# A change to a kernel

A Trainium2 kernel in raw Bass. Each change is traced through the code before it is run; then its result is given, and at the end why.

## The inputs

From the reference program:

~~~python
kernel_name = 'mk_flamingo_gated_d4_seqx_r8_39d388'
~~~

The reference program's inputs, by name, type and shape:

~~~text
x: float32 [32, 64, 128]
ctx_768: float32 [32, 64, 96]
g_xattn: float32 [4]
g_ffn: float32 [4]
L0_xattn_Wq: float32 [128, 128]
L0_xattn_bq: float32 [128]
L0_xattn_Wk: float32 [96, 128]
L0_xattn_bk: float32 [128]
L0_xattn_Wv: float32 [96, 128]
L0_xattn_bv: float32 [128]
L0_ffn_w_gate: float32 [512, 128]
L0_ffn_w_up: float32 [512, 128]
L0_ffn_w_down: float32 [128, 512]
L1_xattn_ln1_g: float32 [128]
L1_xattn_ln1_b: float32 [128]
L1_xattn_ln2_g: float32 [96]
L1_xattn_ln2_b: float32 [96]
L1_xattn_Wq: float32 [128, 128]
L1_xattn_bq: float32 [128]
L1_xattn_Wk: float32 [96, 128]
L1_xattn_bk: float32 [128]
L1_xattn_Wv: float32 [96, 128]
L1_xattn_bv: float32 [128]
L1_xattn_Wo: float32 [128, 128]
L1_xattn_bo: float32 [128]
L1_ffn_gate_w: float32 [16, 128]
L1_ffn_w1: float32 [16, 128, 128]
L1_ffn_w2: float32 [16, 128, 128]
L1_ffn_shared_gu: float32 [256, 128]
L1_ffn_shared_down: float32 [128, 128]
L2_xattn_Wq: float32 [128, 128]
L2_xattn_Wk: float32 [96, 128]
L2_xattn_Wv: float32 [96, 128]
L2_xattn_Wo: float32 [128, 128]
L2_xattn_bo: float32 [128]
L2_ffn_w_gate: float32 [128, 8]
L2_ffn_w1: float32 [8, 128, 256]
L2_ffn_w3: float32 [8, 128, 256]
L2_ffn_w2: float32 [8, 256, 128]
L3_xattn_w_q: float32 [128, 128]
L3_xattn_b_q: float32 [128]
L3_xattn_w_k: float32 [96, 128]
L3_xattn_b_k: float32 [128]
L3_xattn_w_v: float32 [96, 128]
L3_xattn_b_v: float32 [128]
L3_xattn_w_o: float32 [128, 128]
L3_xattn_b_o: float32 [128]
L3_ffn_Wg: float32 [8, 128]
L3_ffn_W1: float32 [8, 352, 128]
L3_ffn_W2: float32 [8, 352, 128]
L3_ffn_W3: float32 [8, 128, 352]
~~~

## The kernel

This version passes the check below. Parts that the changes do not touch are left out, as marked.

~~~python
from contextlib import ExitStack
import numpy as np
import concourse.bass as bass
from concourse import mybir
F32 = mybir.dt.float32
BF16 = mybir.dt.bfloat16
F32R = mybir.dt.float32r
U32 = mybir.dt.uint32
I32 = mybir.dt.int32
ALU = mybir.AluOpType
ACT = mybir.ActivationFunctionType
AX = mybir.AxisListType
P = 128
SEQS, LEN, DIM = 32, 64, 128
CTX = 96
TILES = SEQS * LEN // P
GROUPS = TILES // 4
EPS = 1e-5
HEADS, HEAD = 16, 8
INNER = 512
ROUND = 1.5 * 2.0 ** 23
FAR = -1.0e30
HIGH_BITS = 0xFFFFF000
ATT_DEPTH = 8
QFF_DEPTH = 6
C_IDENT, C_HEAD, C_VALUE, C_SEQ, C_IOTA, C_END = 0, 128, 132, 260, 388, 404
def constants():
    c = np.zeros((P, C_END), np.float32)
    row = np.arange(P)
    c[:, C_IDENT:C_HEAD] = np.eye(P)
    c[:, C_HEAD:C_VALUE] = (row[:, None] // HEAD) % 4 == np.arange(4)[None, :]
    c[:, C_VALUE:C_SEQ] = (row[:, None] // LEN) == (row[None, :] // HEAD) % 2
    c[:, C_SEQ:C_IOTA] = np.where(row[:, None] // LEN == row[None, :] // LEN, 0.0, FAR)
    c[:, C_IOTA:C_END] = np.arange(16)[None, :]
    return c
class Tile:
    def __init__(self, pair, r, least_pair):
        self.t = pair * 2 + r
        self.par = r % 2
        self.half = pair + r // 2
        self.least = least_pair * 2 + r
def tile_steps(eng, body, depth):
    def steps(pair, least, ends):
        for r in range(2):
            def at(d, r=r):
                tile = Tile(pair, r - d, least)
                if ends and not 0 <= tile.t < TILES:
                    return None
                return tile
            body(at)
    first = (depth + 3) // 2
    for pair in range(first):
        steps(pair, pair, True)
    with eng.Fori(first, TILES // 2) as pair:
        steps(pair, first, False)
    for pair in range(TILES // 2, (TILES + depth + 1) // 2):
        steps(pair, pair, True)
def build(nc, a, out, stop_after=8):
    with ExitStack() as ctx:
        def sb(name, shape, dt=F32):
            return ctx.enter_context(nc.sbuf_tensor(name, shape, dt))
        def sem(name):
            return ctx.enter_context(nc.semaphore(name))
# ... lines 64 to 66 left out
        head_mask = const[:, C_HEAD:C_VALUE]
        value_mask = const[:, C_VALUE:C_SEQ]
        seq_mask = const[:, C_SEQ:C_IOTA]
        iota = const[:, C_IOTA:C_END]
        ident16 = sb("ident16", [P, P], BF16)
        ones = sb("ones", [P, P])
        gates = sb("gates", [P, 8])
        att_w = sb("att_w", [P, 4, 4, P])
        att_col = sb("att_col", [P, 4, 2])
# ... lines 76 to 89 left out
        xnn = sb("xnn", [P, 2, P])
        inT = sb("inT", [P, 2, 2, P])
        ctx2 = sb("ctx2", [P, 2, 2, 2, LEN])
        qT = sb("qT", [P, 2, P])
        qz = sb("qz", [P, 2, 4, P])
        kT = sb("kT", [P, 2, P])
        kx = sb("kx", [P, 2, 2, 4, LEN])
        vx = sb("vx", [P, TILES, 2, 8, 18])
        top = sb("top", [P, 2, HEADS])
        prob = sb("prob", [P, 2, HEADS * LEN])
# ... lines 100 to 103 left out
        on = sb("on", [P, 2, P])
        oT = sb("oT", [P, 2, P])
        bias_row = sb("bias_row", [P, P])
        value_col = sb("value_col", [P, 4])
# ... lines 108 to 128 left out
        xT = sb("xT", [P, TILES, P])
        v1 = xT
        gate_nat = sb("gate_nat", [16, 2, P])
        gate_w = sb("gate_w", [P, 3, 16])
# ... lines 133 to 153 left out
        ps = ctx.enter_context(nc.psum_tensor("ps", [P, 8, 512], F32))
# ... lines 155 to 158 left out
        p_qk = ps[:, 6, 0:256]
        p_v = ps[:, 7, 0:256]
        p_y = ps[:, 7, 0:P]
        setup_loaded, later_loaded = sem("setup_loaded"), sem("later_loaded")
        x_loaded, ctx_all_loaded, q_loaded = sem("x_loaded"), sem("ctx_all_loaded"), sem("q_loaded")
# ... lines 164 to 172 left out
        xnn_ready = sem("xnn_ready")
        row_done, row_copied, x_biased = sem("row_done"), sem("row_copied"), sem("x_biased")
        x_stats, ctx_stats, moe_stats = sem("x_stats"), sem("ctx_stats"), sem("moe_stats")
        in_turned, in_copied = sem("in_turned"), sem("in_copied")
        qk_projected, v_projected = sem("qk_projected"), sem("v_projected")
        qk_copied, v_copied = sem("qk_copied"), sem("v_copied")
        scored, top_ready, centered, exped = sem("scored"), sem("top_ready"), sem("centered"), sem("exped")
        p_turned, p_copied_act, p_copied_dve = sem("p_turned"), sem("p_copied_act"), sem("p_copied_dve")
        attended, sum_inverted, normed = sem("attended"), sem("sum_inverted"), sem("normed")
        o_turned, o_copied, y_done = sem("o_turned"), sem("o_copied"), sem("y_done")
        x_done = sem("x_done")
        qw_step, qw_rounded, qw_turned, qw_copied = sem("qw_step"), sem("qw_rounded"), sem("qw_turned"), sem("qw_copied")
        q_gu_ready, hs_top, hs_floor, q_stats = sem("q_gu_ready"), sem("hs_top"), sem("hs_floor"), sem("q_stats")
# ... lines 186 to 205 left out
            def __init__(self, layer, experts, shared, pieces, turned):
                self.layer, self.experts, self.shared = layer, experts, shared
                self.pieces, self.turned = pieces, turned
                self.passes = experts + shared
                self.units = 4 * len(pieces)
        MOES = {1: Moe(1, 16, 1, [(0, 128)], True),
                2: Moe(2, 8, 0, [(0, 128), (128, 128)], False),
                3: Moe(3, 8, 0, [(0, 128), (128, 128), (256, 96)], True)}
        base_units, base_passes, base_turned, base_loads = {}, {}, {}, {}
        u = p_ = tn = 0
        for L, m in MOES.items():
# ... lines 217 to 220 left out
        LOADS = {1: 2, 2: 3, 3: 7}
        def loads_of(L, n):
            return 3 if L == 1 and n == 0 else LOADS[L]
        for par in range(2):
            c = 0
# ... lines 226 to 228 left out
        def loads_until(L, n, half):
            extra = 1 if L == 1 and n.par == 0 else 0
            return (half + 1) * LOADS[L] + base_loads[L, n.par] + extra
        def x_ready(eng, sub, tile=None):
            if sub == 0:
                return
            L = (sub - 1) // 2
            if sub % 2 == 0 and L >= 1:
                eng.wait_ge(moe_used, 4 * (base_passes[L] + MOES[L].passes))
            else:
                base = {1: 0, 2: 16, 3: 32, 5: 48, 7: 64}[sub]
                eng.wait_ge(x_done, base + (TILES if tile is None else tile.t + 1))
        xn_base = {0: 0, 4: 16, 6: 32}
        x_done_base = {0: 0, 1: 16, 2: 32, 4: 48, 6: 64}
        class Att:
            def __init__(self, L):
                self.L, self.sub, self.base = L, 2 * L, 16 * L
                self.multi = L >= 2
                self.mbase = 16 * (L - 2)
                self.obase = 16 * (L - 1)
                self.scale = [1.0, P ** -0.5, HEAD ** -0.5, HEAD ** -0.5][L]
                self.p_oT, self.p_y, self.p_qk = (p_oT, p_y, p_qk) if self.multi else (ps[:, 1, 0:P], ps[:, 2, 0:P], ps[:, 3, 0:256])
        ATT = [Att(L) for L in range(4)]
        def free_again(eng, s, base, tile, lag, per=1):
            if base + per * (tile.least - lag + 1) > 0:
                eng.wait_ge(s, base + per * (tile.t - lag + 1))
        def att_sync(sp, A):
            def body(at):
                if (i := at(0)) is not None:
                    free_again(sp, in_turned, A.base, i, 2)
                    sp.dma_start(ctx_nat[:, i.par, 0:CTX], ctx_d[i.t]).then_inc(ctx_loaded[i.par], 16)
            tile_steps(sp, body, 0)
        def att_pool(pool, A):
            def body(at):
                if (i := at(0)) is not None:
                    free_again(pool, in_turned, A.base, i, 2)
                    pool.tensor_copy(ctx_nat[:, i.par, 0:CTX], ctx_all[:, i.t, :]).then_inc(ctx_placed, 1)
            tile_steps(pool, body, 0)
        def att_vector(dve, A):
            x_ready(dve, A.sub)
            if A.L == 0:
                qff_scales(dve)
                dve.wait_ge(ctx_all_loaded, 16)
            else:
                if A.L == 1:
                    dve.wait_ge(q_stats, TILES)
                else:
                    dve.wait_ge(moe_stats, 4 * (A.L - 1))
                norm_roots(dve, 0)
            dve.wait_ge(row_done, A.L + 1)
            dve.tensor_scalar(bias_row[:, :], ps[:, 7, 0:P], gates[:, A.L:A.L + 1], None, ALU.mult).then_inc(row_copied, 1)
            dve.wait_ge(row_copied, A.L + 1)
            if A.L == 1:
                second = moments[:, 2, :, 1]
                linked_ln(dve, dve.tensor_tensor(second, moments[:, 0, :, 1], rstd[:, 0, :], ALU.mult))
                linked_ln(dve, dve.tensor_tensor(second, second, rstd[:, 0, :], ALU.mult))
                norm_roots(dve, 2)
                linked_ln(dve, dve.tensor_tensor(rstd[:, 2, :], rstd[:, 2, :], rstd[:, 0, :], ALU.mult))
            def body(at):
                if A.multi and (i := at(5)) is not None:
                    dve.wait_ge(p_turned, A.base + i.t + 1)
                    free_again(dve, attended, A.base, i, 2)
                    dve.tensor_copy(probT[:, i.par, 4:8, :], ps[:, 5, :].rearrange("p (m q) -> p m q", q=P)).then_inc(p_copied_dve, 1)
                if A.L >= 1 and (i := at(7)) is not None:
                    dve.wait_ge(y_done, A.obase + i.t + 1)
                    dve.wait_ge(x_biased, A.base + i.t + 1)
                    dve.scalar_tensor_tensor(x[:, i.t, :], A.p_y, gates[:, A.L:A.L + 1], x[:, i.t, :],
                                             ALU.mult, ALU.add).then_inc(x_done, 1)
                if (i := at(0)) is not None:
                    free_again(dve, in_turned, A.base, i, 2)
                    if A.L != 1:
                        norm_tile(dve, A.sub, i)
                    else:
                        r = i.par
                        dve.tensor_scalar(xnn[:, r, :], x[:, i.t, :], moments[:, 0, i.t, 0:1], rstd[:, 2, bass.ds(i.t, 1)],
                                          ALU.subtract, ALU.mult)
                        dve.tensor_scalar(ctx_norm[:, r, 0:CTX], ctx_all[:, i.t, :], moments[:, 1, i.t, 0:1],
                                          rstd[:, 1, bass.ds(i.t, 1)], ALU.subtract, ALU.mult).then_inc(xnn_ready, 1)
                if (i := at(4)) is not None:
                    r = i.par
                    dve.wait_ge(scored, A.base + i.t + 1)
                    free_again(dve, p_turned, A.base, i, 2)
                    if A.multi:
                        sc = p_score.rearrange("p g (n k) -> p g n k", k=LEN)
                        tp = top[:, r, :].rearrange("p (g n) -> p g n", g=4)
                        dve.tensor_reduce(tp, sc, AX.X, ALU.max).then_inc(top_ready, 1)
                        dve.wait_ge(top_ready, A.base + i.t + 1)
                        dve.tensor_tensor(prob[:, r, :].rearrange("p (g n k) -> p g n k", g=4, k=LEN), sc,
                                          tp.unsqueeze(3).broadcast_to([P, 4, 4, LEN]), ALU.subtract).then_inc(centered, 1)
                    else:
                        dve.scalar_tensor_tensor(prob[:, r, 0:P], ps[:, 0, 0:P], A.scale, seq_mask, ALU.mult, ALU.add).then_inc(top_ready, 1)
                        dve.wait_ge(top_ready, A.base + i.t + 1)
                        dve.tensor_reduce(top[:, r, 0:1], prob[:, r, 0:P], AX.X, ALU.max, negate=True).then_inc(centered, 1)
                if (i := at(5)) is not None:
                    r = i.par
                    dve.wait_ge(attended, A.base + i.t + 1)
                    if A.multi:
                        for b in range(2):
                            rows = slice(LEN * b, LEN * b + LEN)
                            last = dve.reciprocal(rinv[rows, r, :].rearrange("p (m j) -> p m j", j=2), p_o[rows, :, b, 16:18])
                        last.then_inc(sum_inverted, 1)
                        free_again(dve, o_turned, A.obase, i, 2)
                        dve.wait_ge(sum_inverted, A.base + i.t + 1)
                        for b in range(2):
                            rows = slice(LEN * b, LEN * b + LEN)
                            last = dve.tensor_tensor(on[rows, r, :].rearrange("p (m j e) -> p m j e", j=2, e=HEAD),
                                                     p_o[rows, :, b, 0:16].rearrange("p m (j e) -> p m j e", j=2),
                                                     rinv[rows, r, :].rearrange("p (m j) -> p m j", j=2).unsqueeze(3)
                                                     .broadcast_to([LEN, 8, 2, HEAD]), ALU.mult)
                        last.then_inc(normed, 1)
                    else:
                        dve.reciprocal(rinv[:, r, 0:1], rsum[:, r, 0:1]).then_inc(sum_inverted, 1)
                        dve.wait_ge(sum_inverted, A.base + i.t + 1)
                        if A.L == 0:
                            dve.tensor_scalar(rgate[:, r:r + 1], rinv[:, r, 0:1], gates[:, 0:1], None, ALU.mult).then_inc(normed, 1)
                            dve.wait_ge(normed, A.base + i.t + 1)
                            dve.wait_ge(x_biased, A.base + i.t + 1)
                            dve.scalar_tensor_tensor(x[:, i.t, :], ps[:, 5, 0:P], rgate[:, r:r + 1], x[:, i.t, :],
                                                     ALU.mult, ALU.add).then_inc(x_done, 1)
                        else:
                            free_again(dve, o_turned, A.obase, i, 2)
                            dve.tensor_scalar(on[:, r, :], ps[:, 5, 0:P], rinv[:, r, 0:1], None, ALU.mult).then_inc(normed, 1)
                if (i := at(2)) is not None:
                    r = i.par
                    dve.wait_ge(v_projected, A.base + i.t + 1)
                    if A.multi:
                        for b in range(2):
                            last = dve.tensor_tensor(vx[:, i.t, b, :, 0:16], p_v[:, P * b:P * b + P].rearrange("p (m c) -> p m c", c=16),
                                                     value_mask.rearrange("p (m c) -> p m c", c=16), ALU.mult)
                        last.then_inc(v_copied, 1)
                    else:
                        dve.tensor_copy(v1[:, i.t, :], p_v[:, 0:P]).then_inc(v_copied, 1)
                if (i := at(2)) is not None:
                    dve.wait_ge(in_turned, A.base + i.t + 1)
                    dve.tensor_tensor(x[:, i.t, :], x[:, i.t, :], bias_row[:, :], ALU.add).then_inc(x_biased, 1)
                if A.L == 0 and (i := at(0)) is not None:
                    dve.bn_stats(stats[:, 1, i.t, :], ctx_all[:, i.t, :]).then_inc(ctx_stats, 1)
                if (i := at(8)) is not None:
                    dve.wait_ge(x_done, x_done_base[A.sub] + i.t + 1)
                    tile_stats(dve, i, A.base)
            tile_steps(dve, body, ATT_DEPTH)
        ln_links = [0]
        def linked_ln(dve, ins):
            ln_links[0] += 1
            ins.then_inc(ln_link, 1)
            dve.wait_ge(ln_link, ln_links[0])
        def tile_stats(dve, i, base):
            dve.bn_stats(stats[:, 0, i.t, :], x[:, i.t, :]).then_inc(x_stats, 1)
        def all_stats(dve, src):
            for t in range(TILES):
                ins = dve.bn_stats(stats[:, 0, t, :], src[:, t, :])
            linked_ln(dve, ins)
        def norm_roots(dve, first, last=None):
            last = first if last is None else last
            def linked(ins):
                linked_ln(dve, ins)
            for n in range(first, min(last, 1) + 1):
                for t in range(TILES):
                    ins = dve.bn_aggr(moments[:, n, t, :], stats[:, n, t, :])
            if first < 2:
                linked(ins)
            some = slice(first, last + 1)
            root, var, half, guess = rstd[:, some, :], nr_a[:, some, :], nr_t[:, some, :], nr_i[:, some, :]
            linked(dve.tensor_scalar(var, moments[:, some, :, 1], EPS, None, ALU.add))
            linked(dve.tensor_scalar(guess, var.bitcast(I32), 1, None, ALU.arith_shift_right))
            linked(dve.tensor_scalar(root.bitcast(I32), guess, -1.0, float(0x5F3759DF), ALU.mult, ALU.add))
            for _ in range(3):
                linked(dve.tensor_tensor(half, var, root, ALU.mult))
                linked(dve.scalar_tensor_tensor(half, half, -0.5, root, ALU.mult, ALU.mult))
                linked(dve.scalar_tensor_tensor(root, half, 1.5, root, ALU.add, ALU.mult))
        def norm_tile(dve, sub, i):
            dve.tensor_scalar(xn[:, i.par, :], x[:, i.t, :], moments[:, 0, i.t, 0:1], rstd[:, 0, bass.ds(i.t, 1)],
                              ALU.subtract, ALU.mult).then_inc(xn_ready, 1)
        def att_scalar(act, A):
            def body(at):
                if (i := at(5)) is not None:
                    act.wait_ge(p_turned, A.base + i.t + 1)
                    free_again(act, attended, A.base, i, 2)
                    if A.multi:
                        act.copy(probT[:, i.par, 0:4, :], ps[:, 4, :].rearrange("p (m q) -> p m q", q=P)).then_inc(p_copied_act, 1)
                    else:
                        act.copy(probT[:, i.par, 0, :], ps[:, 4, 0:P]).then_inc(p_copied_act, 1)
                if (i := at(1)) is not None:
                    r = i.par
                    act.wait_ge(in_turned, A.base + i.t + 1)
                    free_again(act, v_projected, A.base, i, 2)
                    if A.L == 1:
                        act.activation(inT[:, r, 0, :], p_in[:, 0:P], ACT.Identity, bias=ln_col[:, 1:2], scale=ln_col[:, 0:1])
                        act.activation(inT[:, r, 1, :], p_in[:, P:2 * P], ACT.Identity, bias=ln_col[:, 3:4],
                                       scale=ln_col[:, 2:3]).then_inc(in_copied, 1)
                    elif A.multi:
                        act.copy(inT[:, r, 0, :], p_in[:, 0:P])
                        act.copy(ctx2[:, r, :, :, :], p_in[:, P:2 * P].rearrange("p (b k) -> p b k", b=2).unsqueeze(2)
                                 .broadcast_to([P, 2, 2, LEN])).then_inc(in_copied, 1)
                    else:
                        act.copy(inT[:, r, :, :], p_in.rearrange("p (a q) -> p a q", a=2)).then_inc(in_copied, 1)
                if A.L >= 1 and (i := at(6)) is not None:
                    act.wait_ge(o_turned, A.obase + i.t + 1)
                    free_again(act, y_done, A.obase, i, 2)
                    act.copy(oT[:, i.par, :], A.p_oT).then_inc(o_copied, 1)
                if (i := at(4)) is not None:
                    r = i.par
                    act.wait_ge(centered, A.base + i.t + 1)
                    if A.multi:
                        act.activation(prob[:, r, :], prob[:, r, :], ACT.Exp, scale=A.scale).then_inc(exped, 1)
                    else:
                        free_again(act, sum_inverted, A.base, i, 2)
                        act.activation(prob[:, r, 0:P], prob[:, r, 0:P], ACT.Exp, bias=top[:, r, 0:1],
                                       accum_out=rsum[:, r, 0:1]).then_inc(exped, 1)
                if (i := at(2)) is not None:
                    r = i.par
                    act.wait_ge(qk_projected, A.base + i.t + 1)
                    free_again(act, scored, A.base, i, 2)
                    if not A.multi:
                        act.activation(qT[:, r, :], A.p_qk[:, 0:P], ACT.Identity, bias=att_col[:, A.L, 0:1])
                    if A.multi:
                        for g in range(4):
                            rows = slice(32 * g, 32 * g + 32)
                            act.activation(qz[rows, r, g, :], A.p_qk[rows, 0:P], ACT.Identity, bias=att_col[rows, A.L, 0:1])
                        for n in range(4):
                            last = act.activation(kx[:, r, :, n, :], A.p_qk[:, P:2 * P].rearrange("p (b k) -> p b k", b=2),
                                                  ACT.Identity, bias=key_bias4[:, A.L, n:n + 1], scale=head_mask[:, n:n + 1])
                        last.then_inc(qk_copied, 1)
                    else:
                        act.activation(kT[:, r, :], A.p_qk[:, P:2 * P], ACT.Identity, bias=att_col[:, A.L, 1:2]).then_inc(qk_copied, 1)
            tile_steps(act, body, ATT_DEPTH)
        def att_tensor(pe, A):
            wq, wk_, wv, wo = (att_w[:, A.L, n, :] for n in range(4))
            def body(at):
                if (i := at(5)) is not None:
                    r = i.par
                    pe.wait_ge(exped, A.base + i.t + 1)
                    free_again(pe, p_copied_act, A.base, i, 1)
                    if A.multi:
                        free_again(pe, o_copied, A.obase, i, 2)
                        free_again(pe, normed, A.base, i, 1)
                        for m in range(8):
                            last = pe.transpose(ps[:, 4 + m // 4, P * (m % 4):P * (m % 4) + P], prob[:, r, P * m:P * m + P], ident)
                    else:
                        last = pe.transpose(ps[:, 4, 0:P], prob[:, r, 0:P], ident)
                    last.then_inc(p_turned, 1)
                if A.L >= 1 and (i := at(7)) is not None:
                    pe.wait_ge(o_copied, A.obase + i.t + 1)
                    if A.multi:
                        v = at(3)
                        pe.wait_ge(v_copied, A.base + (v.t + 1 if v is not None else TILES))
                    free_again(pe, x_done, x_done_base[A.sub], i, 1)
                    pe.matmul(A.p_y, oT[:, i.par, :], wo, start=True, stop=True).then_inc(y_done, 1)
                if (i := at(1)) is not None:
                    r = i.par
                    if A.L == 1:
                        pe.wait_ge(xnn_ready, i.t + 1)
                    else:
                        pe.wait_ge(xn_ready, xn_base[A.sub] + i.t + 1)
                        if A.L == 0:
                            pe.wait_ge(ctx_loaded[r], 16 * (i.half + 1))
                        else:
                            pe.wait_ge(ctx_placed, A.mbase + i.t + 1)
                    if A.multi:
                        free_again(pe, qk_copied, A.base, i, 2)
                    free_again(pe, in_copied, A.base, i, 1)
                    pe.transpose(p_in[:, 0:P], (xnn if A.L == 1 else xn)[:, r, :], ident)
                    pe.transpose(p_in[:, P:2 * P], (ctx_norm if A.L == 1 else ctx_nat)[:, r, :], ident).then_inc(in_turned, 1)
                if A.L >= 1 and (i := at(6)) is not None:
                    pe.wait_ge(normed, A.base + i.t + 1)
                    if A.multi:
                        p = at(5)
                        pe.wait_ge(p_copied_act, A.base + (p.t + 1 if p is not None else TILES))
                    free_again(pe, o_copied, A.obase, i, 1)
                    pe.transpose(A.p_oT, on[:, i.par, :], ident).then_inc(o_turned, 1)
                def project(i):
                    r = i.par
                    n = at(1) if A.multi else i
                    pe.wait_ge(in_copied, A.base + (n.t + 1 if n is not None else TILES))
                    free_again(pe, qk_copied, A.base, i, 1)
                    pe.matmul(A.p_qk[:, 0:P], wq, inT[:, r, 0, :], start=True, stop=True)
                    keys = ctx2[:, r, :, 0, :] if A.multi else inT[:, r, 1, :]
                    pe.matmul(A.p_qk[:, P:2 * P], wk_, keys, start=True, stop=True).then_inc(qk_projected, 1)
                if not A.multi and (i := at(2)) is not None:
                    project(i)
                if (i := at(5)) is not None:
                    r = i.par
                    pe.wait_ge(p_copied_act, A.base + i.t + 1)
                    pe.wait_ge(v_copied, A.base + i.t + 1)
                    if A.multi:
                        pe.wait_ge(p_copied_dve, A.mbase + i.t + 1)
                        for m in range(8):
                            last = pe.matmul(p_o[:, m, :, :], probT[:, r, m, :], vx[:, i.t, :, m, :], start=True, stop=True)
                    else:
                        free_again(pe, x_done if A.L == 0 else normed, A.base, i, 1)
                        last = pe.matmul(ps[:, 5, 0:P], probT[:, r, 0, :], v1[:, i.t, :], start=True, stop=True)
                    last.then_inc(attended, 1)
                if A.multi and (i := at(2)) is not None:
                    project(i)
                if (i := at(2)) is not None:
                    r = i.par
                    free_again(pe, v_copied, A.base, i, 1)
                    if A.multi:
                        free_again(pe, x_done, x_done_base[A.sub], i, 5)
                    for b in range(2 if A.multi else 1):
                        keys = ctx2[:, r, b, :, :].rearrange("p j k -> p (j k)") if A.multi else inT[:, r, 1, :]
                        last = pe.matmul(p_v[:, P * b:P * b + P], keys, wv, start=True, stop=True)
                    last.then_inc(v_projected, 1)
                if (i := at(3)) is not None:
                    r = i.par
                    pe.wait_ge(qk_copied, A.base + i.t + 1)
                    free_again(pe, centered if A.multi else top_ready, A.base, i, 1)
                    if A.multi:
                        for b in range(2):
                            for g in range(4):
                                last = pe.matmul(ps[LEN * b:LEN * b + LEN, g, 0:256], qz[:, r, g, LEN * b:LEN * b + LEN],
                                                 kx[:, r, b, :, :].rearrange("p n k -> p (n k)"), start=True, stop=True)
                    else:
                        last = pe.matmul(ps[:, 0, 0:P], qT[:, r, :], kT[:, r, :], start=True, stop=True)
                    last.then_inc(scored, 1)
            x_ready(pe, A.sub)
            if A.L == 0:
                pe.matmul(ps[:, 7, 0:P], ones[0:1, :], att_row[0:1, 0, 0, :], start=True, stop=True).then_inc(row_done, 1)
                qff_sum_tensor(pe)
            else:
                if A.L != 2:
                    pe.matmul(ps[:, 7, 0:P], value_bias[:, A.L, :], wo, start=True, stop=False)
                pe.matmul(ps[:, 7, 0:P], ones[0:1, :], att_row[0:1, A.L, 1, :], start=A.L == 2, stop=True).then_inc(row_done, 1)
            pe.wait_ge(row_copied, A.L + 1)
            tile_steps(pe, body, ATT_DEPTH)
        Q_G, Q_U, Q_T, Q_Y = (0, 1), (2, 3), 4, 6
        p16 = ps[:, 4:6, :].rearrange("p b n -> p (b n)").bitcast(BF16)
        p_xq = p16[:, 0:P]
        p_hq = p16[:, 1024:1024 + 512]
        def qff_scales(dve):
            link = [0]
            def linked(ins):
                link[0] += 1
                ins.then_inc(qw_step, 1)
                dve.wait_ge(qw_step, link[0])
            dve.wait_ge(q_loaded, 48)
            linked(dve.tensor_reduce(q_sum[:, 0:3], q_nat[:, :, :], AX.X, ALU.add, apply_absolute_value=True))
            dve.wait_ge(qw_turned, 1)
            linked(dve.tensor_scalar(q_mean[:, 0:3], ps[:, 3, 0:3], 1.0 / (INNER * DIM), EPS, ALU.mult, ALU.max))
            linked(dve.reciprocal(q_scale[:, 0:3], q_mean[:, 0:3]))
            linked(dve.tensor_scalar(q_mean[:, 6:7], q_mean[:, 2:3], gates[:, 4:5], None, ALU.mult))
        def qff_round_weights(pool):
            link = [0]
            def linked(ins):
                link[0] += 1
                ins.then_inc(qw_rounded, 1)
                pool.wait_ge(qw_rounded, link[0])
            pool.wait_ge(qw_step, 3)
            for n in range(3):
                linked(pool.tensor_scalar(q_tmp[:, n, :], q_nat[:, n, :], q_scale[:, n:n + 1], 1.0, ALU.mult, ALU.min))
                linked(pool.tensor_scalar(q_tmp[:, n, :], q_tmp[:, n, :], -1.0, ROUND, ALU.max, ALU.add))
                linked(pool.tensor_scalar(q_int[:, n, :], q_tmp[:, n, :], -ROUND, None, ALU.add))
        def qff_vector(dve):
            dve.wait_ge(x_stats, TILES)
# ... lines 583 to 587 left out
            linked_ln(dve, ins)
            linked_ln(dve, dve.tensor_reduce(q_top[:, 0, :], xn_all[:, :, :], AX.X, ALU.max, apply_absolute_value=True))
            linked_ln(dve, dve.tensor_scalar(q_top[:, 1, :], q_top[:, 0, :], EPS, 1.0 / 127.0, ALU.max, ALU.mult))
            linked_ln(dve, dve.reciprocal(q_top[:, 2, :], q_top[:, 1, :]))
            for t in range(TILES):
                ins = dve.tensor_scalar(xn_all[:, t, :], xn_all[:, t, :], q_top[:, 2, t:t + 1], ROUND, ALU.mult, ALU.add)
            linked_ln(dve, ins)
            for g in range(4):
                dve.tensor_scalar(xq[:, 4 * g:4 * g + 4, :], xn_all[:, 4 * g:4 * g + 4, :], -ROUND, None, ALU.add).then_inc(xq_ready, 1)
            for k in range(2):
                ins = dve.tensor_scalar(q_gu[:, :, k], q_top[:, 1, :], q_mean[:, k:k + 1], None, ALU.mult)
            ins.then_inc(q_gu_ready, 1)
            dve.wait_ge(q_gu_ready, 1)
            def body(at):
                if (i := at(5)) is not None:
                    dve.wait_ge(q_down, i.t + 1)
                    dve.wait_ge(hs_ready, 2 * i.t + 2)
                    dve.scalar_tensor_tensor(x[:, i.t, :], ps[:, Q_Y + i.par, 0:P], hs_down[:, bass.ds(i.t, 1)], x[:, i.t, :],
                                             ALU.mult, ALU.add).then_inc(x_done, 1)
                if (i := at(3)) is not None:
                    r = i.par
                    dve.wait_ge(hq_scaled, i.t + 1)
                    free_again(dve, hq_turned, 0, i, 2)
                    dve.tensor_scalar(hq[:, r, :], hq_t[:, r, :], -ROUND, None, ALU.add).then_inc(hq_ready, 1)
                if (i := at(1)) is not None:
                    r = i.par
# ... lines 614 to 617 left out
                if (i := at(1)) is not None:
                    r = i.par
                    dve.wait_ge(hid_ready, i.t + 1)
                    dve.tensor_reduce(hs_col[:, r, 0:1], hid[:, r, :], AX.X, ALU.max, apply_absolute_value=True).then_inc(hs_top, 1)
                if (i := at(6)) is not None:
                    dve.wait_ge(x_done, 16 + i.t + 1)
                    dve.bn_stats(stats[:, 0, i.t, :], x[:, i.t, :]).then_inc(q_stats, 1)
                if (i := at(1)) is not None:
# ... lines 626 to 634 left out
        def qff_turn_weights(act):
            for n in range(3):
                act.wait_ge(qw_turned, n + 2)
                act.copy(qw[:, n, :], p16[:, 1024 * (n % 2):1024 * (n % 2) + 512]).then_inc(qw_copied, 1)
# ... lines 639 to 660 left out
        def qff_sum_tensor(pe):
            pe.wait_ge(qw_step, 1)
            pe.matmul(ps[:, 3, 0:4], ones[:, :], q_sum[:, 0:4], start=True, stop=True).then_inc(qw_turned, 1)
        def qff_prepare_tensor(pe):
            for n in range(3):
                pe.wait_ge(qw_rounded, 3 * n + 3)
                if n == 2:
                    pe.wait_ge(qw_copied, 1)
                for c in range(4):
                    src = q_int[:, n, P * c:P * c + P]
                    last = pe.transpose(p16[:, 1024 * (n % 2) + P * c:1024 * (n % 2) + P * c + P], src, ident16[:, :])
                last.then_inc(qw_turned, 1)
        def qff_tensor(pe):
# ... lines 674 to 683 left out
            def body(at):
                if (i := at(0)) is not None:
                    r = i.par
                    free_again(pe, hid_ready, 0, i, 2)
                    pe.matmul(ps[:, Q_G[r], :], xqT[:, i.t, :], qw[:, 0, :], start=True, stop=True)
                    pe.matmul(ps[:, Q_U[r], :], xqT[:, i.t, :], qw[:, 1, :], start=True, stop=True).then_inc(gu_ready, 1)
                if (i := at(4)) is not None:
                    r = i.par
                    pe.wait_ge(hq_copied, i.t + 1)
                    free_again(pe, x_done, 16, i, 2)
                    for c in range(4):
                        last = pe.matmul(ps[:, Q_Y + r, 0:P], hqT[:, r, c, :], qw[:, 2, P * c:P * c + P], start=(c == 0), stop=(c == 3))
# ... lines 696 to 703 left out
        BANK_T, BANK_G, BANK_U, BANK_Y = 0, (2, 3), (4, 5), (6, 7)
        class Pass:
            def __init__(self, n, par, half, least):
                self.n, self.par, self.half, self.least = n, par, half, least
            def next(self):
                return Pass(self.n + 1, 1 - self.par, self.half + self.par, self.least + 1)
        def expert_passes(eng, M, body):
            def fixed(n):
                body(Pass(n, n % 2, n // 2, n), n + 1 < M.passes)
            fixed(0)
            fixed(1)
            ends = (M.passes - 1) // 2
            with eng.Fori(1, ends) as pair:
                for r in range(2):
                    body(Pass(pair * 2 + r, r, pair, 2 + r), True)
            for n in range(2 * ends, M.passes):
                fixed(n)
        def weights_sync(sp, M, n, more=True):
            L, r = M.layer, n.par
            if L == 2:
# ... lines 724 to 727 left out
                return
            if L == 3 and n.least >= 2:
                wait_free(sp, w_turned2, 0, 1, n)
            else:
                wait_free(sp, w_turned, base_turned[L], 1, n)
            if L == 1:
                if isinstance(n.n, int) and n.n == 0:
                    gu = a["L1_ffn_shared_gu"]
                    sp.dma_start(w_nat[:, r, 0, 0:P], gu[0:P, :]).then_inc(w_loaded[r], 16)
# ... lines 737 to 746 left out
        def wait_free(eng, s, base, per, n, lag=2):
            if base + per * (n.least - lag + 1) > 0:
                eng.wait_ge(s, base + per * (n.n - lag + 1))
        def moe_sync(sp, M):
            L = M.layer
            if L == 1:
                sp.wait_ge(x_done, 32)
            if L == 2:
                sp.wait_ge(moe_y, 4 * base_passes[2])
                sp.wait_ge(w_copied, base_turned[2])
            if L == 3:
                sp.wait_ge(moe_y, 4 * base_passes[3])
            expert_passes(sp, M, lambda n, more: weights_sync(sp, M, n))
        def turn_weights(pe, M, n):
# ... lines 761 to 764 left out
            wait_free(pe, w_copied, base_turned[L], 1, n, 1)
            shared = L == 1 and isinstance(n.n, int) and n.n == 0
            if L == 3:
                for k in range(2):
# ... lines 769 to 779 left out
        def moe_tensor(pe, M):
            L, nc_ = M.layer, len(M.pieces)
            ub, yb, sub = base_units[L], 4 * base_passes[L], 2 * L + 1
            x_ready(pe, sub)
            if L != 2:
                k = 0 if L == 1 else 1
# ... lines 786 to 794 left out
            for g in range(4):
                pe.wait_ge(x_copied, 4 * (L - 1) + g + 1)
                for t in range(4 * g, 4 * g + 4):
                    last = pe.matmul(ps[:, BANK_Y[1], 16 * t:16 * t + 16], xT[:, t, :], gate_w[:, L - 1, :], start=True, stop=True)
            last.then_inc(logits_done, 1)
            turn_weights(pe, M, Pass(0, 0, 0, 0))
# ... lines 801 to 803 left out
            def body(n, more):
# ... lines 805 to 810 left out
                pe.wait_ge(w_low, base_passes[L] + n.n + 1)
                up = L != 1 or (isinstance(n.n, int) and n.n == 0)
                def down(g):
                    pe.wait_ge(units_h, ub + M.units * n.n + nc_ * (g + 1))
                    if g == 1 and isinstance(n.n, int) and n.n == 0:
                        pe.wait_ge(logits_copied, L)
                    wait_free_group(pe, moe_used, yb, n, g, 2)
                    for j in range(4):
                        for c, (off, size) in enumerate(M.pieces):
                            last = pe.matmul(ps[:, BANK_Y[g % 2], P * j:P * j + P], h[0:size, g % 2, c, P * j:P * j + P],
                                             w_dn[0:size, r, c, :], start=(c == 0), stop=(c == nc_ - 1))
                    last.then_inc(moe_y, 1)
                for g in range(4):
                    for c, (off, size) in enumerate(M.pieces):
# ... lines 825 to 830 left out
                        for kind, bank in enumerate((BANK_G, BANK_U)[:2 if up else 1]):
                            p_unit = ps[0:size, bank[s], :]
                            pe.matmul(p_unit, w_hi[:, r, kind, off:off + size], high, start=True, stop=False)
                            pe.matmul(p_unit, w_hi[:, r, kind, off:off + size], low, start=False, stop=False)
                            last = pe.matmul(p_unit, w_lo[:, r, kind, off:off + size], high, start=False, stop=True)
                        last.then_inc(units_up, 1)
                    if more and g == 1:
                        turn_weights(pe, M, n.next())
                    if g:
                        down(g - 1)
                    if more and g == 1:
                        turn_rest(pe, M, n.next())
                down(3)
            expert_passes(pe, M, body)
        def wait_free_group(eng, s, base, n, g, lag):
            if base + 4 * n.least + g - lag + 1 > 0:
                eng.wait_ge(s, base + 4 * n.n + g - lag + 1)
        def moe_scalar(act, M):
# ... lines 849 to 871 left out
            def body(n, more):
                r = n.par
                up = L != 1 or (isinstance(n.n, int) and n.n == 0)
                for g in range(4):
                    for c, (off, size) in enumerate(M.pieces):
# ... lines 877 to 882 left out
                        else:
                            wait_free_group(act, moe_y, yb, n, g, 2)
                            act.activation(h[0:size, g % 2, c, :], ps[0:size, BANK_G[k % 2], :], ACT.Silu).then_inc(units_h, 1)
                    if more and g == 1:
                        copy_weights(act, M, n.next())
                        copy_rest(act, M, n.next())
# ... lines 889 to 908 left out
        def copy_rest(act, M, n):
            if M.layer == 3:
                act.wait_ge(w_turned2, n.n + 1)
                act.copy(w_dn[0:96, n.par, 2, :], ps[0:96, BANK_T, 0:P]).then_inc(w_copied, 1)
        w_part, w_turned2 = sem("w_part"), sem("w_turned2")
        def turn_rest(pe, M, n):
            if M.layer == 3:
                pe.wait_ge(w_part, n.n + 1)
                pe.transpose(ps[0:96, BANK_T, 0:P], w_nat[:, n.par, 2, 256:352], ident).then_inc(w_turned2, 1)
# ... lines 918 to 933 left out
        def split_scalar(act, M, n):
            L, r = M.layer, n.par
            wide = [0, 128, 256, 352][L]
            kinds = slice(0, 1 if L == 1 and not (isinstance(n.n, int) and n.n == 0) else 2)
            act.wait_ge(w_masked, base_passes[L] + n.n + 1)
            wait_free(act, moe_y, 4 * base_passes[L], 4, n)
            act.copy(w_hi[:, r, kinds, 0:wide], w_mask[:, kinds, 0:wide]).then_inc(w_high, 1)
        def moe_vector(dve, M):
            L, nc_ = M.layer, len(M.pieces)
            ub, yb, sub = base_units[L], 4 * base_passes[L], 2 * L + 1
            K, E = {1: 4, 2: 2, 3: 2}[L], M.experts
# ... lines 945 to 960 left out
            def linked(ins):
                link[0] += 1
                ins.then_inc(route_link, 1)
                dve.wait_ge(route_link, link[0])
# ... lines 965 to 1016 left out
            def body(n, more):
                up = L != 1 or (isinstance(n.n, int) and n.n == 0)
                def add(g):
                    dve.wait_ge(moe_y, yb + 4 * n.n + g + 1)
                    wait_free(dve, moe_used, yb + g, 4, n, 1) if n.least else None
# ... lines 1022 to 1050 left out
        NAMES = {0: ("L0_xattn_Wq", "L0_xattn_Wk", "L0_xattn_Wv", None),
# ... lines 1052 to 1054 left out
        COLS = [(0, 0, "L0_xattn_bq"), (0, 1, "L0_xattn_bk"), (1, 0, "L1_xattn_bq"), (1, 1, "L1_xattn_bk"),
                (3, 0, "L3_xattn_b_q"), (3, 1, "L3_xattn_b_k")]
        ROWS = [(0, 0, "L0_xattn_bv"), (1, 0, "L1_xattn_bv"), (1, 1, "L1_xattn_bo"), (2, 1, "L2_xattn_bo"),
                (3, 0, "L3_xattn_b_v"), (3, 1, "L3_xattn_b_o")]
        SETUP = 16 * (3 + 3 + 3)
        LATER = 16 * (12 + 4 + 5 + 4 + 3 + 3)
        def column(name):
            return a[name].rearrange("(p n) -> p n", n=1)
        def row(name):
            return a[name].rearrange("(n p) -> n p", n=1)
# ... lines 1065 to 1067 left out
            def load(to, src):
                n[0] += 16
                sp.dma_start(to, src).then_inc(signal[0], 16)
            def weights(L):
                for k, name in enumerate(NAMES[L]):
                    if name:
                        rows = P if k in (0, 3) else CTX
                        load(att_w[0:rows, L, k, :], a[name])
                for l, k, name in COLS:
                    if l == L:
                        load(att_col[:, L, k:k + 1], column(name))
                for l, k, name in ROWS:
                    if l == L:
                        load(att_row[0:1, L, k, :], row(name))
# ... lines 1082 to 1107 left out
        def setup_pool(pool):
# ... lines 1109 to 1118 left out
            pool.memset(qz[:, :, :, :], 0.0)
            pool.memset(vx[:, :, :, :, :], 0.0).then_inc(setup_pad, 1)
        def setup_norms(dve):
            dve.wait_ge(x_loaded, 16)
            all_stats(dve, x)
            norm_roots(dve, 0)
        def setup_vector(dve):
            dve.wait_ge(setup_loaded, SETUP)
            dve.wait_ge(setup_pad, 1)
            dve.tensor_copy(ident16[:, :], ident).then_inc(setup_done, 1)
            dve.tensor_copy(vx[:, :, :, :, 16:18].rearrange("p t b m j -> p (t b) m j"),
                            value_mask.rearrange("p (m j e) -> p m j e", j=2, e=HEAD)[:, :, :, 0].unsqueeze(1)
                            .broadcast_to([P, 2 * TILES, 8, 2]))
        def later_pool(pool):
            pool.wait_ge(later_loaded, LATER)
            for L in range(2, 4):
                pool.tensor_scalar(key_bias4[:, L, :], head_mask, att_col[:, L, 1:2], None, ALU.mult)
            for L in (1, 3):
                ins = pool.tensor_scalar(value_bias[:, L, :], ones[:, :], value_col[:, L:L + 1], None, ALU.mult)
            ins.then_inc(later_done, 1)
# ... lines 1139 to 1157 left out
        def _(pool):
            setup_pool(pool)
            qff_round_weights(pool)
            later_pool(pool)
            for L in (2, 3):
                if 2 * L < stop_after:
                    att_pool(pool, ATT[L])
        @block.scalar
        def _(act):
            act.wait_ge(setup_loaded, SETUP)
            act.activation(gates[:, :], gates[:, :], ACT.Tanh).then_inc(gates_done, 1)
            for L in range(4):
                if L == 1:
# ... lines 1171 to 1195 left out
        def _(dve):
            setup_norms(dve)
            setup_vector(dve)
            dve.wait_ge(gates_done, 1)
            for L in range(4):
                if 2 * L < stop_after:
                    att_vector(dve, ATT[L])
                if 2 * L + 1 < stop_after:
                    qff_vector(dve) if L == 0 else moe_vector(dve, MOES[L])
_INS = ["x", "ctx_768", "g_xattn", "g_ffn",
# ... lines 1206 to 1216 left out
STOP = 8
def kernel(**inputs):
# ... lines 1219 to 1224 left out
    for name in _INS + ["const"]:
        a = constants() if name == "const" else _np.ascontiguousarray(inputs[name])
        arrays[f"in_{name}_dram"] = a
        aps[name] = nc.dram_tensor(f"in_{name}_dram", a.shape, _mybir.dt.from_np(a.dtype), kind="ExternalInput").ap()
    out = nc.dram_tensor("out_0_dram", (SEQS, LEN, DIM), F32, kind="ExternalOutput").ap()
# ... lines 1230 to 1233 left out
~~~

## The check

Each version is built for the chip and then run in the instruction-level simulator with its race detector on. The run must end, and the outputs must be finite and agree with the reference within bounds. A version can fail by a data race, a semaphore race, a deadlock, NaN or inf, wrong values, a read of memory that it has not written, or a refusal by the build. The simulator fills memory that was never written with NaN and refuses most reads of bytes that still belong to an earlier tile. The race detector takes semaphore waits and drains, with what follows from them, as order. Queue order serves between TensorE's matmuls and transposes, except in the row-tile case below; on another engine it does not order a compute instruction's write after an earlier compute instruction's read, whatever the distance. It also counts as data races, when nothing orders them, two engines on one PSUM bank and 32-partition quadrant, reads included; two matmuls from different row tiles of one tiling mode into one bank and quadrant; and two Pool instructions in which different Q7 cores both read or both write the same 16 partitions, the cores being counted from each operand's start partition. A wait on an engine's compute instruction covers its earlier compute instructions. Most reads of SBUF or PSUM bytes last written under another tensor's name are refused, padding included.

## Change 1, to the kernel above

~~~diff
--- before.py
+++ after.py
@@ -289,11 +289,16 @@
                     dve.wait_ge(p_turned, A.base + i.t + 1)
                     free_again(dve, attended, A.base, i, 2)
                     dve.tensor_copy(probT[:, i.par, 4:8, :], ps[:, 5, :].rearrange("p (m q) -> p m q", q=P)).then_inc(p_copied_dve, 1)
-                if A.L >= 1 and (i := at(7)) is not None:
-                    dve.wait_ge(y_done, A.obase + i.t + 1)
-                    dve.wait_ge(x_biased, A.base + i.t + 1)
-                    dve.scalar_tensor_tensor(x[:, i.t, :], A.p_y, gates[:, A.L:A.L + 1], x[:, i.t, :],
-                                             ALU.mult, ALU.add).then_inc(x_done, 1)
+                if (i := at(2)) is not None:
+                    r = i.par
+                    dve.wait_ge(v_projected, A.base + i.t + 1)
+                    if A.multi:
+                        for b in range(2):
+                            last = dve.tensor_tensor(vx[:, i.t, b, :, 0:16], p_v[:, P * b:P * b + P].rearrange("p (m c) -> p m c", c=16),
+                                                     value_mask.rearrange("p (m c) -> p m c", c=16), ALU.mult)
+                        last.then_inc(v_copied, 1)
+                    else:
+                        dve.tensor_copy(v1[:, i.t, :], p_v[:, 0:P]).then_inc(v_copied, 1)
                 if (i := at(0)) is not None:
                     free_again(dve, in_turned, A.base, i, 2)
                     if A.L != 1:
@@ -348,16 +353,11 @@
                         else:
                             free_again(dve, o_turned, A.obase, i, 2)
                             dve.tensor_scalar(on[:, r, :], ps[:, 5, 0:P], rinv[:, r, 0:1], None, ALU.mult).then_inc(normed, 1)
-                if (i := at(2)) is not None:
-                    r = i.par
-                    dve.wait_ge(v_projected, A.base + i.t + 1)
-                    if A.multi:
-                        for b in range(2):
-                            last = dve.tensor_tensor(vx[:, i.t, b, :, 0:16], p_v[:, P * b:P * b + P].rearrange("p (m c) -> p m c", c=16),
-                                                     value_mask.rearrange("p (m c) -> p m c", c=16), ALU.mult)
-                        last.then_inc(v_copied, 1)
-                    else:
-                        dve.tensor_copy(v1[:, i.t, :], p_v[:, 0:P]).then_inc(v_copied, 1)
+                if A.L >= 1 and (i := at(7)) is not None:
+                    dve.wait_ge(y_done, A.obase + i.t + 1)
+                    dve.wait_ge(x_biased, A.base + i.t + 1)
+                    dve.scalar_tensor_tensor(x[:, i.t, :], A.p_y, gates[:, A.L:A.L + 1], x[:, i.t, :],
+                                             ALU.mult, ALU.add).then_inc(x_done, 1)
                 if (i := at(2)) is not None:
                     dve.wait_ge(in_turned, A.base + i.t + 1)
                     dve.tensor_tensor(x[:, i.t, :], x[:, i.t, :], bias_row[:, :], ALU.add).then_inc(x_biased, 1)
@@ -467,13 +467,16 @@
                     else:
                         last = pe.transpose(ps[:, 4, 0:P], prob[:, r, 0:P], ident)
                     last.then_inc(p_turned, 1)
-                if A.L >= 1 and (i := at(7)) is not None:
-                    pe.wait_ge(o_copied, A.obase + i.t + 1)
+                if (i := at(2)) is not None:
+                    r = i.par
+                    pe.wait_ge(in_copied, A.base + i.t + 1)
+                    free_again(pe, v_copied, A.base, i, 1)
                     if A.multi:
-                        v = at(3)
-                        pe.wait_ge(v_copied, A.base + (v.t + 1 if v is not None else TILES))
-                    free_again(pe, x_done, x_done_base[A.sub], i, 1)
-                    pe.matmul(A.p_y, oT[:, i.par, :], wo, start=True, stop=True).then_inc(y_done, 1)
+                        free_again(pe, x_done, x_done_base[A.sub], i, 6)
+                    for b in range(2 if A.multi else 1):
+                        keys = ctx2[:, r, b, :, :].rearrange("p j k -> p (j k)") if A.multi else inT[:, r, 1, :]
+                        last = pe.matmul(p_v[:, P * b:P * b + P], keys, wv, start=True, stop=True)
+                    last.then_inc(v_projected, 1)
                 if (i := at(1)) is not None:
                     r = i.par
                     if A.L == 1:
@@ -520,15 +523,13 @@
                     last.then_inc(attended, 1)
                 if A.multi and (i := at(2)) is not None:
                     project(i)
-                if (i := at(2)) is not None:
-                    r = i.par
-                    free_again(pe, v_copied, A.base, i, 1)
+                if A.L >= 1 and (i := at(7)) is not None:
+                    pe.wait_ge(o_copied, A.obase + i.t + 1)
                     if A.multi:
-                        free_again(pe, x_done, x_done_base[A.sub], i, 5)
-                    for b in range(2 if A.multi else 1):
-                        keys = ctx2[:, r, b, :, :].rearrange("p j k -> p (j k)") if A.multi else inT[:, r, 1, :]
-                        last = pe.matmul(p_v[:, P * b:P * b + P], keys, wv, start=True, stop=True)
-                    last.then_inc(v_projected, 1)
+                        v = at(2)
+                        pe.wait_ge(v_copied, A.base + (v.t + 1 if v is not None else TILES))
+                    free_again(pe, x_done, x_done_base[A.sub], i, 1)
+                    pe.matmul(A.p_y, oT[:, i.par, :], wo, start=True, stop=True).then_inc(y_done, 1)
                 if (i := at(3)) is not None:
                     r = i.par
                     pe.wait_ge(qk_copied, A.base + i.t + 1)
~~~

### Trace

1. Hunks in diff order.
- DVE, top of body: the at(7) residual (A.p_y, x, x_done) leaves, and the at(2) value copy (p_v to vx or v1, v_copied) takes its place.
- DVE, after at(5): the value copy leaves, and the residual takes its place.
- PE, after the prob transposes: the at(7) y matmul (p_y, y_done) leaves. The at(2) value matmul (p_v, v_projected) enters with a new in_copied wait and x_done lag 6 instead of 5.
- PE, after project: the value matmul leaves, and y enters with `v = at(2)` instead of at(3).

2. Bank 7 in multi layers: p_v is `ps[:, 7, 0:256]`, p_y is `ps[:, 7, 0:P]`. PE step s now runs V(s-2) first and Y(s-7) later. Can V(s-2) overwrite a y that DVE is still reading? The last Y before it is tile s-8. With t=s-2, `free_again(pe, x_done, ..., i, 6)` waits for base+t-5, the increment of tile t-6=s-8. In L=2 (base 48), step 8 has V(6) waiting for 49, which is tile 0's; step 7 has V(5) waiting for 48, with no y written yet. Middle, step 12: V(10) waits for 53, tile 4. Lag 6 is exact.

3. Can Y(s-7) overwrite p_v(s-2) while DVE copies it? Y waits v_copied base+(s-2)+1. Step 7: base+6, tile 5. Step 17: tile 15. Step 18: at(2) is None at the ends, so the wait is base+16, already the full count. In the Fori (first=5, steps 10 to 15) at never returns None, and tiles s-2 run from 8 to 13. V against the previous copy is closed by v_copied lag 1. The row product in bank 7 is closed by `pe.wait_ge(row_copied, A.L + 1)`.

4. Operands of V: previously project, running first, supplied the in_copied wait. Now `pe.wait_ge(in_copied, A.base + i.t + 1)` stands in V itself, and ACT writes inT and ctx2 before that increment. First read covered, L=0 included.

5. ACT reuses inT[r]/ctx2[r] after `free_again(act, v_projected, A.base, i, 2)`. Project(t-2) reads the same slot and now follows V(t-2), so v_projected no longer covers it. Is project unprotected? ACT also waits in_turned for tile t, from PE step t+1, while project(t-2) is issued in PE step t, in multi and single alike. A wait on a PE instruction covers its earlier ones, so in_turned orders that read.

6. Deadlock, PE step s in order. The prob transpose needs exped(s-5), normed(s-6), o_copied(s-7): all from ACT or DVE step s-1. V needs in_copied(s-2), v_copied(s-3), x_done(s-8): step s-1 as well. The in transposes need xn_ready(s-1), DVE step s-1. Attended needs p_copied_dve(s-5), the first DVE work of step s, which depends on the prob transpose. Project needs in_copied(s-1) in multi, from ACT step s after the in transposes, and in_copied(s-2) in single, from ACT step s-1. Y needs v_copied(s-2), from DVE step s after V. Scores need centered or top_ready(s-4), from DVE step s after the value copy, with scored(s-4) from PE step s-1.

7. The DVE side: value copy waits V (PE early), at(4) waits scores of step s-1, at(5) waits attended(s-5), the residual waits y_done(s-7). None precedes something PE needs to reach it; Y itself needs only x_done(s-8). No cycle, and the tail only drops participants.

8. Removed waits. Y's o_copied(s-7) used to precede the in transposes; multi still waits it in the prob transpose, and p_oT waits it by lag 1. In L=1, Y's x_done lag 1 moves with p_y in bank 2, the only memory it guards. oT reuse stays on y_done lag 2: oT(s-5), written in step s+1, needs Y(s-7) of step s.

9. DVE writes after its own reads: rinv and on at tile s-5 follow attended(s-5), whose PE chain waited normed(s-6) in multi and L=1; L=0 waits x_done. top and prob follow scored(s-4) and p_turned(s-6). x at(7) follows x_biased, and at(8) waits x_done(s-8). vx and v1 are per tile, and attended waits v_copied. Nothing rested on the residual's early place.

10. PSUM semantics: V and Y each use start and stop, so no open accumulation is cleared. Operands are unchanged in shape and engine. Lines 155 to 158, placing p_in, p_o and p_oT, are left out; their relative order on PE is unchanged.

11. No fault found. The riskiest new access is V into bank 7 against the residual's read of p_y, closed by x_done with lag 6; the reverse is closed by `v = at(2)`. The forecast is a pass.

Verdict before the run: it passes the check (chance of passing: 91 in 100).

### Result

The version passed the check.

## Why change 1 passed

A near version failed with a data race:

~~~text
RaceCondition: Single-core race (core 0)
WRITE(inT) without proper synchronization with prior op READ(inT) which is PE instruction #5, but this WRITE is only synchronized with PE instructions through #4.
Prior Instruction I-2368 :  PE Matmult out=[dt.float32@ps_set+3584:[[4096, 128], [1, 128]]] in=[dt.float32@att_w_set+256:[[2048, 128], [1, 128]], dt.float32@inT_set+128:[[512, 128], [1, 128]]] start_tensor_calc=True stop_tensor_calc=True tile_size=(128, 128) tile_position=(0, 0)  update:S[v_projected]++1
Current Instruction I-423 : ACT TensorCopy wait:S[in_turned]>=1 out=[dt.float32@inT_set:[[512, 128], [1, 256]]] in=[dt.float32@ps_set+3072:[[4096, 128], [1, 256]]]  update:S[in_copied]++1
~~~

From that version to this one:

~~~diff
--- before.py
+++ after.py
@@ -470,4 +470,5 @@
                 if (i := at(2)) is not None:
                     r = i.par
+                    pe.wait_ge(in_copied, A.base + i.t + 1)
                     free_again(pe, v_copied, A.base, i, 1)
                     if A.multi:
~~~

The place most easily broken is the value matmul's read of `inT` or `ctx2`. Before the change it came after `project`, whose `in_copied` wait covered it. Now it comes before, so it needs `pe.wait_ge(in_copied, A.base + i.t + 1)`, the one line the near version lacks.

That version's message names the pair. PE instruction #5 multiplies `att_w_set+256` (`wv` of layer 0) by `inT_set+128` into `ps_set+3584`, which is 7 × 512, bank 7: the value matmul of tile 0. The ACT write of `inT` waits only `in_turned>=1`, the transposes of step 1, which covers PE through #4. For tile 0 `free_again(pe, v_copied, A.base, i, 1)` emits no wait in L=0 (the count is 0), and without the `in_copied` wait nothing made the read wait for the copy. Here the wait orders it after `in_copied`.

The rule, from the message and the check: separate engines need a semaphore between the write and the read.

The other new risk, bank 7 shared by `p_v` and `p_y` in multi layers, holds through `x_done` with lag 6 (V(s-2) after the residual read of tile s-8) and through `v = at(2)` before Y. Removing either was not run.

On a chip. No chip run of this version is shown, and a pass in the simulator leaves that open.

The trace in hindsight. The forecast was right. Step 4 decided it: it found that `project` used to supply the `in_copied` wait and quoted the line that replaces it, which the near version's race confirms. Steps 2 and 3 close bank 7, with counts that hold: 49 for V(6), 53 for V(10), base+6 at step 7. Step 5 closes the reuse of `inT` after `project`.

Step 7 is false in "Y itself needs only x_done(s-8)": Y also waits `o_copied` of tile s-7 and, in multi, `v_copied` of tile s-2. Step 6 already lists the latter, and neither makes a cycle.

Step 10 rests on lines 155 to 158, left out, for `p_in`, `p_o` and `p_oT`; the pass settles that doubt for the simulator only.

To carry over. When a matmul is moved ahead of another that waited for their shared input, give it its own wait on the engine that writes that input, and recount the lags on any PSUM bank whose order of users is swapped.
